# A change to a kernel

A Trainium2 kernel in raw Bass. Each change is traced through the code before it is run; then its result is given, and at the end why.

## The inputs

From the reference program:

~~~python
kernel_name = 'mk_xattn_ffn_d2_seqx_r8_838e70'
~~~

The reference program's inputs, by name, type and shape:

~~~text
x: float32 [128, 64, 128]
ctx_1024: float32 [128, 64, 128]
L0_xattn_igate_w: float32 [8, 384]
L0_xattn_igate_b: float32 [8]
L0_xattn_fgate_w: float32 [8, 384]
L0_xattn_fgate_b: float32 [8]
L0_xattn_ln_scale: float32 [128]
L0_ffn_router_w: float32 [8, 128]
L0_ffn_experts_bias: float32 [8]
L0_ffn_w1: float32 [8, 128, 256]
L0_ffn_w3: float32 [8, 128, 256]
L0_ffn_w2: float32 [8, 256, 128]
L0_ffn_sw1: float32 [1, 128, 256]
L0_ffn_sw3: float32 [1, 128, 256]
L0_ffn_sw2: float32 [1, 256, 128]
L1_xattn_Wq: float32 [128, 128]
L1_xattn_bq: float32 [128]
L1_xattn_Wk: float32 [128, 128]
L1_xattn_bk: float32 [128]
L1_xattn_Wv: float32 [128, 128]
L1_xattn_bv: float32 [128]
L1_xattn_Wp: float32 [128, 128]
L1_xattn_bp: float32 [128]
L1_ffn_w1: float32 [8, 128, 352]
L1_ffn_w3: float32 [8, 128, 352]
L1_ffn_w2: float32 [8, 352, 128]
~~~

## The kernel

This version passes the check below. Parts that the changes do not touch are left out, as marked.

~~~python
from contextlib import ExitStack
import numpy as np
import concourse.bass as bass
from concourse import mybir
F32 = mybir.dt.float32
BF16 = mybir.dt.bfloat16
F16 = mybir.dt.float16
U32 = mybir.dt.uint32
ACT = mybir.ActivationFunctionType
ALU = mybir.AluOpType
AX = mybir.AxisListType
B, S, D = 128, 64, 128
TOKENS = B * S
P = 128
TILES = 4
GROUP = TILES * P
GB = GROUP // S
GROUPS = TOKENS // GROUP
# ... lines 19 to 26 left out
MASKED = -1.0e30
A_ROW = S
# ... lines 29 to 42 left out
ONE = 1
# ... lines 44 to 47 left out
C1 = S // E1
# ... lines 49 to 92 left out
class SplitWeights:
    def __init__(self, nc, ctx, sems):
# ... lines 95 to 98 left out
        self.hi, self.lo = ([self.table[:, :, 2 * w + part, :] for w in range(3)] for part in range(2))
# ... lines 100 to 103 left out
        self.half, self.minus_half = r.sb("half", [P, 1]), r.sb("minus_half", [P, 1])
# ... lines 105 to 122 left out
    def prepare_vector(self, v, ps):
# ... lines 124 to 137 left out
        v.tensor_scalar(self.half[:, :], self.y_unscale[:, :], 0.5, None, ALU.mult)
# ... lines 139 to 152 left out
    def prepare_scalar(self, act):
        act.wait_ge(self.step, ONE + 10)
        for w in range(3):
            act.activation(self.hi[w], by_unit(self.raw[w]), ACT.Identity, scale=self.scale_of(w)).then_inc(self.fed, 1)
# ... lines 157 to 159 left out
class HeadBuffers:
# ... lines 161 to 163 left out
    def clear(self, v, blank):
# ... lines 165 to 167 left out
        for k in range(3):
            for n in range(2):
                v.memset(self.vheads[k][n * S:(n + 1) * S, :, :, n, DH1:VW1], 1.0).then_inc(blank, 1)
class LayerNorm:
# ... lines 172 to 196 left out
    def root(self, pool, n, k):
# ... lines 198 to 200 left out
        pool.tensor_scalar(self.shifted[k][:, :], self.mv[k][:, :, 1], LN_EPS, None, ALU.add).then_inc(self.shifted_done, 1)
# ... lines 202 to 234 left out
class Early:
    def __init__(self, nc, ctx):
        buf = lambda name, shape: ctx.enter_context(nc.sbuf_tensor(f"early_{name}", shape, F32))
        self.xnT, self.ctxT = buf("xnT", [D, TOKENS]), buf("ctxT", [D, TOKENS])
        self.floor = buf("floor", [P, PAIRS, H0])
def phase_gates(nc, sems, a, s, res, early, split):
    with ExitStack() as ctx:
# ... lines 242 to 261 left out
        def _(sp):
# ... lines 263 to 270 left out
            for g in range(GROUPS):
                sp.dma_start(early.ctxT[:, tokens(g)], a["ctxT"][:, tokens(g)]).then_inc(ctx_in[g], 16)
# ... lines 273 to 281 left out
        def _(v):
# ... lines 283 to 291 left out
            v.tensor_tensor(wkv[:, :], wk[:, :], wv[:, :], ALU.add).then_inc(const_in, 1)
# ... lines 293 to 298 left out
        def _(pe):
# ... lines 300 to 308 left out
            for g in range(GROUPS):
# ... lines 310 to 312 left out
                pe.matmul(psG[g % 2][0:2 * H0, :], wkv[:, :], early.ctxT[:, tokens(g)], start=True, stop=False)
# ... lines 314 to 336 left out
def phase_decay(nc, sems, a, s, split, early):
    N = H0 * S
    with ExitStack() as ctx:
# ... lines 340 to 357 left out
        def _(sp):
# ... lines 359 to 364 left out
            for n in range(NSPLIT):
                sp.wait_ge(m_done, ONE + n + 1)
                for c in range(2):
                    sp.dma_start(s["m_rows"][2 * n + c].rearrange("(b m t) -> b m t", m=HP0, t=S),
# ... lines 369 to 371 left out
        def _(v):
# ... lines 373 to 376 left out
            v.tensor_scalar(t3[:, :], t2[:, :], 1.0, None, ALU.add).then_inc(dve_done, 1)
# ... lines 378 to 380 left out
            step(v.tensor_tensor_scan(cs[:, :], keep[:, :], logf[:, :], 0.0, ALU.mult, ALU.add))
            step(v.tensor_tensor(am[:, :], ig, cs[:, :], ALU.subtract))
            def part(whole, parts, n, done):
# ... lines 384 to 387 left out
            part(am, a_parts, 0, a_done)
            part(rest, a_parts, 1, a_done)
            part(rest, a_parts, 2, a_done)
            step(v.tensor_tensor_scan(peak[:, :], drop[:, :], am[:, :], 0.0, ALU.add, ALU.max))
# ... lines 392 to 394 left out
            part(neg_peak, m_parts, 0, m_done)
            part(rest, m_parts, 1, m_done)
            part(rest, m_parts, 2, m_done)
            split.prepare_vector(v, psW)
        @block.scalar
        def _(act):
            act.wait_ge(dve_done, ONE + 1)
            act.activation(t2[:, :], t1[:, :], ACT.Exp, scale=-1.0).then_inc(act_step, 1)
# ... lines 403 to 415 left out
        def _(pe):
            pe.wait_ge(const_in, ONE + 48)
            pe.wait_ge(dve_done, ONE + 3)
            for h in range(H0):
                for b2 in range(2):
                    ins = pe.matmul(psE[b2 * S:(b2 + 1) * S, h * PAIRS:(h + 1) * PAIRS], neg_max[:, h * S:(h + 1) * S],
                                    ident[:, b2::2], start=True, stop=True)
            ins.then_inc(turned, 1)
            split.prepare_tensor(pe, psW)
def phase_mlstm(nc, sems, a, s, early, res, front, cell):
    N = H0 * S
    with ExitStack() as ctx:
        r = Room(nc, ctx, sems, "mlstm")
        qmask = r.sb("qmask", [D, HP0])
        keys = [r.sb(f"keys{k}", [D, GB, 2, S]) for k in range(2)]
        queries = [r.sb(f"queries{k}", [D, GB, HP0, S]) for k in range(2)]
# ... lines 432 to 500 left out
        def _(pe):
            def scores(g, i):
# ... lines 503 to 508 left out
                for b2 in range(2):
                    b = 2 * i + b2
                    ins = pe.matmul(psS[c][:, b2 * HP0 * S:(b2 + 1) * HP0 * S], keys[g % 2][:, b, :, :].rearrange("p n t -> p (n t)"),
                                    queries[g % 2][:, b, :, :].rearrange("p m t -> p (m t)"), start=True, stop=True)
                ins.then_inc(qk_done, 1)
            def values(g, i):
# ... lines 515 to 520 left out
                for m in range(HP0):
                    for b2 in range(2):
                        at, col = (i % 2) * H0 * VW0 + 2 * m * VW0, (b2 * HP0 + m) * S
                        ins = pe.matmul(psV[g % 2][i // 2][b2 * S:(b2 + 1) * S, at:at + 2 * VW0], cT[c][:, col:col + S],
                                        vals[g % 2][:, (2 * i + b2) * HP0 + m, :, :].rearrange("p n w -> p (n w)"), start=True, stop=True)
# ... lines 526 to 541 left out
        def _(act):
            def spread_queries(g, part):
                if g >= 2:
                    act.wait_ge(qk_done, ONE + TILES * (g - 1))
                for m in part:
                    ins = act.activation(queries[g % 2][:, :, m, :], early.xnT[:, tokens(g)].rearrange("p (b t) -> p b t", b=GB),
                                         ACT.Identity, scale=qmask[:, m:m + 1])
                if part[-1] == HP0 - 1:
# ... lines 550 to 572 left out
        def _(v):
# ... lines 574 to 582 left out
            def divide(g):
# ... lines 584 to 596 left out
                steps(v.tensor_scalar(norm[:, :, :], norm[:, :, :], CELL_EPS, None, ALU.add))
# ... lines 598 to 619 left out
class Cell:
# ... lines 621 to 642 left out
    def apply(self, act, g):
# ... lines 644 to 648 left out
        for t in range(TILES):
            ins = act.activation(self.y[k][:, t, :], self.h[k][:, t, :], ACT.Identity, bias=self.start[k][:, t:t + 1],
                                 scale=self.ln.rstd[k][:, t:t + 1])
        ins.then_inc(self.y_done, 1)
    def finish(self, pool, g):
# ... lines 654 to 658 left out
        pool.tensor_tensor(x, x, y[:, :, :], ALU.add).then_inc(self.tail_done, 1)
# ... lines 660 to 671 left out
    def next_root(self, pool, n, first, last):
        cols = slice(first * TILES, last * TILES)
        pool.wait_ge(self.next_step, ONE + 2 * last)
        pool.tensor_scalar(self.shifted[:, cols], self.res.mv[:, cols, 1], LN_EPS, None, ALU.add).then_inc(self.root_step, 1)
# ... lines 676 to 685 left out
    def __init__(self, nc, ctx, sems, a, split):
        r = self.room = Room(nc, ctx, sems, "moe_in")
        self.ident = split.ident
        self.router, self.bias, self.iota = r.sb("router", [D, E0]), r.sb("bias", [P, E0]), r.sb("iota", [P, E0])
        self.earlier, self.every = r.sb("earlier", [P, P], BF16), r.sb("every", [P, P], BF16)
        self.region, self.region8 = r.sb("region", [P, TILES * E0]), r.sb("region8", [P, E0])
        self.steps512 = r.sb("steps512", [P, GROUPS])
        self.order, self.ones8 = r.sb("order", [P, SLOT_TILES]), r.sb("ones8", [P, E0])
        self.loaded = r.sem("loaded")
        self.consts = ((self.router, a["router"]), (self.bias, a["router_b"]), (self.iota, a["iota"]),
                       (self.earlier, a["earlier"].bitcast(BF16)), (self.every, a["every"].bitcast(BF16)),
                       (self.region, a["region"]), (self.region8, a["region8"]), (self.steps512, a["steps512"]),
                       (self.order, a["order"]), (self.ones8, a["ones8"]))
    def load(self, sp):
        for dst, src in self.consts:
            sp.dma_start(whole(dst), src).then_inc(self.loaded, 16)
class Routing:
    def __init__(self, nc, ctx):
        self.x = ctx.enter_context(nc.sbuf_tensor("res_x", [P, GROUPS * TILES, D], F32))
        self.row = ctx.enter_context(nc.sbuf_tensor("res_row", [P, GROUPS * TILES, 2], U32))
        self.slot = ctx.enter_context(nc.sbuf_tensor("res_slot", [P, GROUPS * TILES, 2], U32))
        self.cw = ctx.enter_context(nc.sbuf_tensor("res_cw", [P, GROUPS * TILES, 2], F32))
        self.mv = ctx.enter_context(nc.sbuf_tensor("res_mv", [P, GROUPS * TILES, 2], F32))
# ... lines 709 to 715 stand in the diff
        region, region8, steps512, order, ones8 = front.region, front.region8, front.steps512, front.order, front.ones8
        xn = cell.xn + [r.sb(f"xn{k}", [P, TILES, D]) for k in range(2, 4)]
        xnT = [r.sb(f"xnT{k}", [D, GROUP]) for k in range(2)]
        x_hi = [r.sb(f"x_hi{k}", [D, GROUP], F16) for k in range(2)]
        x_lo = [r.sb(f"x_lo{k}", [D, GROUP], F16) for k in range(2)]
        logits, top = r.sb("logits", [P, TILES, E0]), r.sb("top", [P, TILES, 8])
        where, wheref = r.sb("where", [P, TILES, 8], U32), r.sb("wheref", [P, TILES, 2])
        chosen = r.sb("chosen", [P, GROUPS * TILES, 2, E0])
        shift, moved = r.sb("shift", [P, E0]), r.sb("moved", [P, GROUPS * TILES, 2])
        either = [r.sb(f"either{k}", [P, TILES, E0], BF16) for k in range(2)]
        before_ = [r.sb(f"before{k}", [P, E0], BF16) for k in range(2)]
        both = r.sb("both", [P, E0])
        rank, picked = r.sb("rank", [P, TILES, E0]), r.sb("picked", [P, TILES, 2, E0])
        place = r.sb("place", [P, GROUPS * TILES, 2])
        gap, tanh = r.sb("gap", [P, GROUPS * TILES]), r.sb("tanh", [P, GROUPS * TILES])
        count = r.sb("count", [P, E0])
        tiles, ends = r.sb("tiles", [P, E0]), r.sb("ends", [P, E0])
        owner, begun = r.sb("owner", [P, SLOT_TILES]), r.sb("begun", [P, SLOT_TILES])
        offset, first_row = r.sb("offset", [P, SLOT_TILES]), r.sb("first_row", [P, SLOT_TILES])
        rows, owners = r.sb("rows", [P, SLOT_TILES], U32), r.sb("owners", [P, SLOT_TILES], U32)
        tails = r.sb("tails", [P, E0], U32)
        act_g = [r.sb(f"act_g{c}", [P, GROUP]) for c in range(CH0)]
        hid = [[r.sb(f"hid{u}{c}", [P, GROUP]) for c in range(CH0)] for u in range(2)]
        past, past_tiles = (hid[0][c][:, 0:SLOT_TILES * E0].rearrange("p (j e) -> p j e", e=E0) for c in range(2))
        full = past_tiles[:, 0:GROUPS, :].rearrange("p g e -> p e g")
        h_hi = [[r.sb(f"h_hi{u}{c}", [P, GROUP], F16) for c in range(CH0)] for u in range(3)]
        h_lo = [[r.sb(f"h_lo{u}{c}", [P, GROUP], F16) for c in range(CH0)] for u in range(3)]
        wt = [r.sb(f"wt{k}", [P, 6, HID0], F16) for k in range(NW)]
        xs = [*xn, cell.y[1], r.sb("xs5", [P, TILES, D])]
        y = [*cell.h, cell.y[0]]
        psT, psRK, psKV = r.ps("psT", [P, GROUP]), r.ps("psRK", [P, 512]), r.ps("psKV", [P, 512])
        psR, psK = psRK[:, 0:P], psRK[:, P:2 * P]
        psG = [r.ps(f"psG{c}", [P, GROUP]) for c in range(CH0)]
        psU = [r.ps(f"psU{c}", [P, GROUP]) for c in range(CH0)]
        psY = r.ps("psY", [P, TILES, D])
        w_done = r.sem("w")
        blank_done, tails_done, tails_in = r.sem("blank"), r.sem("tails"), r.sem("tails_in")
        xn_done, turned, x_hi_done, x_lo_done = r.sem("xn"), r.sem("turned"), r.sem("x_hi"), r.sem("x_lo")
        routed, either_done, counted, placed = r.sem("routed"), r.sem("either"), r.sem("counted"), r.sem("placed")
        scattered = [r.pool_dma_sem(f"scattered{q}") for q in range(4)]
        up_done, silu_done, h_done = r.sem("up"), r.sem("silu"), r.sem2("h")
        hi_done, lo_done, y_done, added = r.sem2("hi"), r.sem2("lo"), r.sem("y"), r.sem("added")
        front_step, gap_done, tanh_done, map_done = r.sem("front_step"), r.sem("gap"), r.sem("tanh"), r.sem("map")
        xs_in = [r.sem(f"xs_in{k}") for k in range(NB)]
        y_out = [r.sem(f"y_out{k}") for k in range(3)]
        k_full, k_raw, v_full, v_raw, v_moved = r.sem("k_full"), r.sem("k_raw"), r.sem("v_full"), r.sem("v_raw"), r.sem("v_moved")
# ... lines 762 to 774 stand in the diff
                sp.dma_start(s["xs"][bass.ds(tail, GROUP), :].rearrange("(p t) d -> p t d", p=P), y[0][:, :, :]).then_inc(tails_in, 16)
            sp.wait_ge(map_done, ONE + 1)
            sp.wait_ge(tails_in, ONE + 16 * (E0 + 1))
            for q in range(4):
                sp.wait_ge(scattered[q], 16 * 2 * TILES * (GROUPS // 4))
            def load(j):
                b, u = j % NB, GROUPS + j
                row = sp.value_load(rows[0:1, j:j + 1], min_val=0, max_val=E0 * REGION)
                if j >= NB:
                    sp.wait_ge(turned, ONE + u - NB + 1)
                sp.dma_start(xs[b][:, :, :], s["xs"][bass.ds(row, GROUP), :].rearrange(
                    "(p t) d -> p t d", p=P)).then_inc(xs_in[b], 16)
            def store(j):
                sp.wait_ge(added, ONE + GROUPS + j + 1)
                sp.dma_start(s["ys"][j * GROUP:(j + 1) * GROUP, :].rearrange("(p t) d -> p t d", p=P),
                             y[j % 3][:, :, :]).then_inc(y_out[j % 3], 16)
            for j in range(NB - 1):
                load(j)
            for j in range(SLOT_TILES):
# ... lines 794 to 801 stand in the diff
                pool.wait_ge(placed, ONE + g + 1)
                for t in range(TILES):
                    for n in range(2):
                        at = res.row[:, g * TILES + t, n:n + 1]
                        pool.indirect_dma_start(out=s["xs"], out_offset=bass.IndirectOffsetOnAxis(ap=at, axis=0),
                                                in_=xn[g % 4][:, t, :], in_offset=None).then_inc(scattered[g % 4], 16)
            def low_part(u):
                for c in range(CH0):
                    pool.wait_ge(hi_done[c], ONE + u + 1)
                    pool.tensor_tensor(h_lo[u % 3][c][:, :], hid[u % 2][c][:, :], h_hi[u % 3][c][:, :],
                                       ALU.subtract).then_inc(lo_done[c], 1)
            cell.begin(pool, GROUPS - 1)
            pool.memset(y[0][:, :, :], 0.0).then_inc(blank_done, 1)
            cell.finish(pool, GROUPS - 2)
            cell.finish(pool, GROUPS - 1)
            for g in range(GROUPS):
                scatter(g)
                if g == 0:
                    cell.next_root(pool, 6, GROUPS - 4, GROUPS)
            for u in range(GROUPS, UNITS):
                low_part(u)
        @block.tensor
        def _(pe):
            def turn(u):
# ... lines 826 to 828 left out
                else:
                    pe.wait_ge(xs_in[j % NB], ONE + 16 * (j // NB + 1))
                pe.wait_ge(x_lo_done, ONE + u)
                for t in range(TILES):
                    src = xn[u % 4] if j < 0 else xs[j % NB]
# ... lines 834 to 841 left out
            def count_(g):
                pe.wait_ge(either_done, ONE + g + 1)
                pe.wait_ge(placed, ONE + g)
                m = either[g % 2][:, :, :].rearrange("p t e -> p (t e)")
                pe.matmul(psK[:, 0:T4], earlier[:, :], m, start=True, stop=False)
                pe.matmul(psK[:, E0:T4], every[:, :], m[:, 0:T4 - E0], start=False, stop=False)
                pe.matmul(psK[:, 2 * E0:T4], every[:, :], m[:, 0:T4 - 2 * E0], start=False, stop=False)
                pe.matmul(psK[:, 3 * E0:T4], every[:, :], m[:, 0:T4 - 3 * E0], start=False, stop=False)
                pe.matmul(psK[:, 0:T4], every[:, :], before_[g % 2][:, :].unsqueeze(1).to_broadcast([P, TILES, E0]),
                          start=False, stop=True).then_inc(counted, 1)
            def project_k(g):
                pe.wait_ge(v_raw, ONE + g)
                pe.matmul(psKV[:, :], given.wk[:, :], given.ctxT[:, (g + 1) * GROUP:(g + 2) * GROUP], start=True, stop=True).then_inc(k_full, 1)
            def project_v(g):
                pe.wait_ge(k_raw, ONE + g + 1)
                for t in range(TILES):
                    at = (g + 1) * GROUP + t * P
                    ins = pe.matmul(psKV[:, t * P:(t + 1) * P], given.ctxT[:, at:at + P], given.wv[:, :], start=True, stop=True)
                ins.then_inc(v_full, 1)
# ... lines 861 to 864 left out
            def up_weights(u, w, part, c):
                cols = slice(c * P, (c + 1) * P)
                if u >= GROUPS:
                    return wt[(u - GROUPS) % NW][:, 2 * w + part, cols]
                return sw.table[:, E0, 2 * w + part, cols]
            def down_weights(u, part, c):
                if u >= GROUPS:
                    return wt[(u - GROUPS) % NW][:, 4 + part, c * D:(c + 1) * D]
                return sw.table[:, E0, 4 + part, c * D:(c + 1) * D]
# ... lines 874 to 877 left out
                for c in range(CH0):
                    pe.wait_ge(h_done[c], ONE + u)
                    for w, ps in enumerate((psG, psU)):
                        pe.matmul(ps[c][:, :], up_weights(u, w, 0, c), x_hi[u % 2][:, :], start=True, stop=False)
                        pe.matmul(ps[c][:, :], up_weights(u, w, 0, c), x_lo[u % 2][:, :], start=False, stop=False)
                        ins = pe.matmul(ps[c][:, :], up_weights(u, w, 1, c), x_hi[u % 2][:, :], start=False, stop=True)
                    ins.then_inc(up_done, 1)
            def down(u):
                for c in range(CH0):
                    pe.wait_ge(lo_done[c], ONE + u + 1)
                pe.wait_ge(added, ONE + u)
                for t in range(TILES):
                    cols = slice(t * P, (t + 1) * P)
                    for c in range(CH0):
                        hi, lo = h_hi[u % 3][c][:, cols], h_lo[u % 3][c][:, cols]
                        pe.matmul(psY[:, t, :], hi, down_weights(u, 0, c), start=(c == 0), stop=False)
                        pe.matmul(psY[:, t, :], hi, down_weights(u, 1, c), start=False, stop=False)
                        ins = pe.matmul(psY[:, t, :], lo, down_weights(u, 0, c), start=False, stop=(c == CH0 - 1))
                ins.then_inc(y_done, 1)
            pe.wait_ge(front.loaded, ONE + 16 * len(front.consts))
            turn(0)
            route(0)
            for g in range(GROUPS):
# ... lines 901 to 906 stand in the diff
                    pe.wait_ge(given.loaded, ONE + 16 * given.count)
                if g >= AHEAD:
# ... lines 909 to 928 stand in the diff
            down(UNITS - 1)
        @block.scalar
        def _(act):
            def xT_out(u):
                act.wait_ge(turned, ONE + u + 1)
                if u < GROUPS:
                    if u >= 2:
                        act.wait_ge(routed, ONE + u - 1)
                    act.activation(xnT[u % 2][:, :], psT[:, :], ACT.Copy)
                if u >= 2:
                    act.wait_ge(up_done, ONE + CH0 * (u - 1))
                act.activation(x_hi[u % 2][:, :], psT[:, :], ACT.Copy, scale=X_SCALE).then_inc(x_hi_done, 1)
            def gate(u, c):
                act.wait_ge(up_done, ONE + CH0 * u + c + 1)
                act.wait_ge(h_done[c], ONE + u)
                act.activation(act_g[c][:, :], psG[c][:, :], ACT.Silu, scale=sw.unscale[:, 0:1]).then_inc(silu_done, 1)
            def high_part(u, c):
                act.wait_ge(h_done[c], ONE + u + 1)
                if u >= 3:
                    act.wait_ge(y_done, ONE + u - 2)
                act.activation(h_hi[u % 3][c][:, :], hid[u % 2][c][:, :], ACT.Copy).then_inc(hi_done[c], 1)
            def k_out(g):
# ... lines 951 to 964 stand in the diff
                if u + 1 < GROUPS:
                    xT_out(u + 1)
                if u > AHEAD:
                    v_out(u - 1 - AHEAD)
                gate(u, 0)
                if u:
                    high_part(u - 1, 1)
                gate(u, 1)
                high_part(u, 0)
                if u >= AHEAD:
# ... lines 975 to 985 stand in the diff
                    xT_out(u + 1)
                gate(u, 0)
                if u > GROUPS:
# ... lines 989 to 996 stand in the diff
            def normalise(g):
                if g >= 4:
                    v.wait_ge(scattered[g % 4], 16 * 2 * TILES * (g // 4))
                cell.next_apply(v, g, xn[g % 4]).then_inc(xn_done, 1)
            def low_x(u):
                v.wait_ge(x_hi_done, ONE + u + 1)
                v.scalar_tensor_tensor(out=x_lo[u % 2][:, :], in0=psT[:, :], scalar=X_SCALE, in1=x_hi[u % 2][:, :],
                                       op0=ALU.mult, op1=ALU.subtract).then_inc(x_lo_done, 1)
            def choose(g):
                k = g % 2
                v.wait_ge(routed, ONE + g + 1)
                step(v.tensor_tensor(logits[:, :, :], psR[:, 0:T4].rearrange("p (t e) -> p t e", t=TILES),
                                     bias[:, :].unsqueeze(1).to_broadcast([P, TILES, E0]), ALU.add))
                for t in range(TILES):
                    ins = v.max(top[:, t, :], logits[:, t, :])
                step(ins)
                v.tensor_tensor(gap[:, group(g)], top[:, :, 0], top[:, :, 1], ALU.subtract).then_inc(gap_done, 1)
                for t in range(TILES):
                    ins = v.max_index(where[:, t, :], top[:, t, :], logits[:, t, :])
                step(ins)
                step(v.tensor_copy(wheref[:, :, :], where[:, :, 0:2]))
                step(v.tensor_tensor(chosen[:, group(g), :, :], wheref[:, :, :].unsqueeze(3).to_broadcast([P, TILES, 2, E0]),
                                     iota[:, :].unsqueeze(1).unsqueeze(1).to_broadcast([P, TILES, 2, E0]), ALU.is_equal))
                if g >= 2:
                    v.wait_ge(counted, ONE + g - 1)
                v.tensor_tensor(either[k][:, :, :], chosen[:, group(g), 0, :], chosen[:, group(g), 1, :], ALU.add).then_inc(either_done, 1)
            def carry(g):
                k = g % 2
                v.wait_ge(either_done, ONE + g + 1)
                step(v.tensor_reduce(both[:, :], either[k][:, :, :].rearrange("p t e -> p e t"), AX.X, ALU.add))
                if g:
                    v.wait_ge(counted, ONE + g)
                return v.tensor_tensor(before_[1 - k][:, :], before_[k][:, :], both[:, :], ALU.add)
            def place_(g):
                k = g % 2
                v.wait_ge(counted, ONE + g + 1)
                step(v.tensor_tensor(rank[:, :, :], psK[:, 0:T4].rearrange("p (t e) -> p t e", t=TILES),
                                     region[:, :].rearrange("p (t e) -> p t e", t=TILES), ALU.add))
                step(v.tensor_tensor(picked[:, :, :, :], chosen[:, group(g), :, :],
                                     rank[:, :, :].unsqueeze(2).to_broadcast([P, TILES, 2, E0]), ALU.mult))
                step(v.tensor_reduce(place[:, group(g), :], picked[:, :, :, :], AX.X, ALU.add))
# ... lines 1038 to 1049 left out
            def add(g):
                v.wait_ge(y_done, ONE + g + 1)
                v.scalar_tensor_tensor(out=res.x[:, group(g), :], in0=psY[:, :, :], scalar=sw.y_unscale[:, 0:1],
                                       in1=res.x[:, group(g), :], op0=ALU.mult, op1=ALU.add).then_inc(added, 1)
# ... lines 1054 to 1057 left out
                    v.wait_ge(y_out[j % 3], ONE + 16 * (j // 3))
                v.tensor_scalar(y[j % 3][:, :, :], psY[:, :, :], sw.y_unscale[:, 0:1], None, ALU.mult).then_inc(added, 1)
            def weights_of(j):
                owner_of = v.value_load(owners[0:1, j:j + 1], min_val=0, max_val=E0)
                v.tensor_copy(wt[j % NW][:, :, :], sw.table[:, bass.ds(owner_of, 1), :, :].rearrange(
                    "p e w h -> p (e w) h")).then_inc(w_done, 1)
            def map_tiles():
                v.wait_ge(counted, ONE + GROUPS + 1)
                step(v.tensor_copy(count[:, :], psK[:, 0:E0]))
                v.tensor_tensor(tails[:, :], count[:, :], region8[:, :], ALU.add).then_inc(tails_done, 1)
                step(v.tensor_tensor(full[:, :, :], count[:, :].unsqueeze(2).to_broadcast([P, E0, GROUPS]),
                                     steps512[:, :].unsqueeze(1).to_broadcast([P, E0, GROUPS]), ALU.is_gt))
                step(v.tensor_reduce(tiles[:, :], full[:, :, :], AX.X, ALU.add))
                step(v.tensor_tensor_scan(ends[:, :], ones8[:, :], tiles[:, :], 0.0, ALU.mult, ALU.add))
                step(v.tensor_tensor(past[:, :, :], ends[:, :].unsqueeze(1).to_broadcast([P, SLOT_TILES, E0]),
                                     order[:, :].unsqueeze(2).to_broadcast([P, SLOT_TILES, E0]), ALU.is_le))
                step(v.tensor_reduce(owner[:, :], past[:, :, :], AX.X, ALU.add))
                step(v.tensor_tensor(past_tiles[:, :, :], past[:, :, :],
                                     tiles[:, :].unsqueeze(1).to_broadcast([P, SLOT_TILES, E0]), ALU.mult))
                step(v.tensor_reduce(begun[:, :], past_tiles[:, :, :], AX.X, ALU.add))
                step(v.tensor_tensor(offset[:, :], order[:, :], begun[:, :], ALU.subtract))
                step(v.tensor_scalar(offset[:, :], offset[:, :], float(GROUP), None, ALU.mult))
                step(v.scalar_tensor_tensor(out=first_row[:, :], in0=owner[:, :], scalar=float(REGION), in1=offset[:, :],
# ... lines 1081 to 1086 stand in the diff
                step(v.tensor_tensor(chosen[:, :, :, :].rearrange("p g n e -> p (g n) e"),
                                     chosen[:, :, :, :].rearrange("p g n e -> p (g n) e"),
                                     shift[:, :].unsqueeze(1).to_broadcast([P, GROUPS * TILES * 2, E0]), ALU.mult))
                step(v.tensor_reduce(moved[:, :, :], chosen[:, :, :, :], AX.X, ALU.add))
                step(v.tensor_tensor(res.slot[:, :, :], place[:, :, :], moved[:, :, :], ALU.add))
            def shares():
                v.wait_ge(tanh_done, ONE + 1)
                v.tensor_scalar(res.cw[:, :, 0], tanh[:, :], 0.5, 0.5, ALU.mult, ALU.add)
                step(v.tensor_scalar(res.cw[:, :, 1], tanh[:, :], -0.5, 0.5, ALU.mult, ALU.add))
            step(v.memset(before_[0][:, :], 0.0))
            cell.next_statistics(v, GROUPS - 3)
            low_x(0)
            v.wait_ge(front.loaded, ONE + 16 * len(front.consts))
            choose(0)
            for g in range(GROUPS):
                if g + 1 < GROUPS:
                    low_x(g + 1)
                gated(g, 0)
                gated(g, 1)
                if g < 2:
                    cell.next_statistics(v, GROUPS - 2 + g)
                if g + 2 < GROUPS:
                    normalise(g + 2)
                place_(g)
                ins = carry(g)
                if g + 1 < GROUPS:
                    step(ins)
                    choose(g + 1)
                else:
                    ins.then_inc(either_done, 1)
                low_part(g)
# ... lines 1118 to 1129 stand in the diff
                    low_x(u + 1)
                gated(u, 0)
                gated(u, 1)
                if u >= GROUPS + 2:
# ... lines 1134 to 1139 stand in the diff
class AttnInputs:
    def __init__(self, nc, ctx, sems, a, front):
        r = self.room = Room(nc, ctx, sems, "attn_in")
        self.ident, self.identb = front.ident, r.sb("identb", [P, P], BF16)
        self.wq, self.wk, self.wv, self.wp = (r.sb(n, [D, D]) for n in ("wq", "wk", "wv", "wp"))
        self.bq, self.bk, self.bvs, self.bp = r.sb("bq", [D, 1]), r.sb("bk", [D, 1]), r.sb("bvs", [D, P]), r.sb("bp", [P, D])
        self.qmask, self.kmask = r.sb("qmask", [D, 2]), r.sb("kmask", [D, 4])
        self.ctxT = r.sb("ctxT", [D, GROUP + TOKENS])
        self.loaded = r.sem("loaded")
        self.a = a
        self.consts = ((self.wq, a["wq"]), (self.wk, a["wk"]), (self.wv, a["wv"]), (self.wp, a["wp"]),
                       (self.bq, a["bq"]), (self.bk, a["bk"]), (self.bvs, a["bvs"]), (self.bp, a["bp"]),
                       (self.qmask, a["qmask"]), (self.kmask, a["kmask"]),
                       (self.identb, a["identb"].bitcast(BF16)))
        self.count = len(self.consts) + len(CTX_PARTS) - 1
    def load(self, sp):
        for dst, src in self.consts:
            sp.dma_start(whole(dst), src).then_inc(self.loaded, 16)
        for n in range(len(CTX_PARTS) - 1):
            first, last = CTX_PARTS[n] * GROUP, CTX_PARTS[n + 1] * GROUP
            sp.dma_start(self.ctxT[:, GROUP + first:GROUP + last], self.a["ctxT"][:, first:last]).then_inc(self.loaded, 16)
def phase_attention(nc, sems, a, s, hb, res, ffn, given, raw, sw, cell):
    HN, HM, HR = 2, 4, 2
    RH = D // HR
    with ExitStack() as ctx:
        r = Room(nc, ctx, sems, "attn")
        ident, identb, vraw = given.ident, given.identb, given.ctxT
        wq, wp, bq, bk, bvs, bp = given.wq, given.wp, given.bq, given.bk, given.bvs, given.bp
        qmask, kmask = given.qmask, given.kmask
# ... lines 1169 to 1171 left out
        QUARTER, KEYS = HR * HM * P, GB * HM * S
# ... lines 1173 to 1179 left out
        queries = [r.sb(f"queries{q}", [D, GB, HN, S]) for q in range(3)]
        last = 2 * QUARTER + 4 * GROUP
        keys = [spare[:, last:last + KEYS].rearrange("p (b m t) -> p b m t", b=GB, m=HM), *(r.sb(f"keys{q}", [D, GB, HM, S]) for q in range(1, 3))]
# ... lines 1183 to 1229 left out
        def _(pool):
# ... lines 1231 to 1238 left out
            def add_bias(g):
                pool.wait_ge(xn_done, ONE + g + 1)
                pool.tensor_tensor(res.x[:, group(g), :], res.x[:, group(g), :], bias[:, :].unsqueeze(1).to_broadcast([P, TILES, D]),
                                   ALU.add).then_inc(xb_done, 1)
# ... lines 1243 to 1267 left out
        def _(pe):
# ... lines 1269 to 1278 left out
            def plain(g, i):
# ... lines 1280 to 1285 left out
                for b2 in range(2):
                    b = 2 * i + b2
                    for rr in range(HR):
                        rows = slice(rr * RH, (rr + 1) * RH)
                        ins = pe.matmul(bank[:, rr * 512 + b2 * HM * S:rr * 512 + (b2 + 1) * HM * S],
# ... lines 1291 to 1297 left out
            def scores(g, i):
                pe.wait_ge(shift_done, ONE + g + 1)
                pe.wait_ge(prob_done, ONE + 4 * g + i)
                for b2 in range(2):
                    b = 2 * i + b2
                    for mp in range(HM // 2):
                        for rr in range(HR):
                            rows = slice(rr * RH, (rr + 1) * RH)
                            at = rr * 512 + (b2 * HM // 2 + mp) * P
                            pe.matmul(psT[:, at:at + P], keys[g % 3][rows, b, 2 * mp:2 * mp + 2, :].rearrange("p m t -> p (m t)"),
                                      queries[g % 3][rows, b, :, :].rearrange("p n t -> p (n t)"), start=True, stop=False)
                        for rr in range(HR):
                            rows = slice(rr * RH, (rr + 1) * RH)
                            at = rr * 512 + (b2 * HM // 2 + mp) * P
                            ins = pe.matmul(psT[:, at:at + P], sel[rows, b, mp, :], shift[rows, :], start=False, stop=True)
                ins.then_inc(scores_done, 1)
            def values(g, i):
# ... lines 1315 to 1319 left out
                for at in range(HP1):
                    rr, n, mp = at // 4, at // 2 % 2, at % 2
                    for b2 in range(2):
                        ins = pe.matmul(psO[i % 2][b2 * S:(b2 + 1) * S, at * 2 * VW1:(at + 1) * 2 * VW1],
                                        probT[i % 2][:, rr, b2, mp, n * S:(n + 1) * S],
                                        vheads[g % 3][:, 2 * i + b2, at, :, :].rearrange("p n w -> p (n w)"), start=True, stop=True)
# ... lines 1326 to 1382 left out
        def _(act):
            def tokens(g):
                return slice(g * GROUP, (g + 1) * GROUP)
            def k_out(g):
                if g >= 3:
                    act.wait_ge(scores_done, ONE + 4 * (g - 2))
                for m in range(HM):
                    ins = act.activation(keys[g % 3][:, :, m, :], raw[:, tokens(g)].rearrange("p (b t) -> p b t", b=GB), ACT.Identity,
                                         bias=kbias[:, m:m + 1], scale=kmask[:, m:m + 1])
                ins.then_inc(k_done, 1)
# ... lines 1393 to 1395 left out
            def q_out(g):
# ... lines 1397 to 1399 left out
                for n in range(HN):
                    ins = act.activation(queries[g % 3][:, :, n, :], psF[:, :].rearrange("p (b t) -> p b t", b=GB), ACT.Identity,
                                         bias=qbias[:, n:n + 1], scale=qmask[:, n:n + 1])
                ins.then_inc(q_done, 1)
            def v_out(g):
                if g >= 3:
                    act.wait_ge(values_done, ONE + 4 * (g - 2))
                for half in range(2):
                    rows = slice(half * S, (half + 1) * S)
                    ins = act.activation(vheads[g % 3][rows, :, :, half, 0:DH1],
                                         vraw[rows, tokens(g)].rearrange("p (b m w) -> p b m w", b=GB, m=HP1), ACT.Copy)
                ins.then_inc(v_done, 1)
# ... lines 1412 to 1421 left out
            for g in range(2):
                k_out(g)
            act.wait_ge(blank, ONE + 9)
            for g in range(2):
                v_out(g)
# ... lines 1427 to 1429 left out
            for g in range(LAST):
# ... lines 1431 to 1433 left out
                if two:
                    k_out(g + 2)
# ... lines 1436 to 1447 left out
                if two:
                    v_out(g + 2)
        @block.vector
        def _(v):
            def combine(g):
                x, pick = res.x[:, group(g), :], picks[g % 2]
                v.wait_ge(picks_in[g % 2], 16 * 2 * TILES * (g // 2 + 1))
                for t in range(TILES):
                    ins = v.scalar_tensor_tensor(out=x[:, t, :], in0=pick[0][:, t, :], scalar=res.cw[:, g * TILES + t, 0:1],
                                                 in1=x[:, t, :], op0=ALU.mult, op1=ALU.add)
                ins.then_inc(sum_step, 1)
                v.wait_ge(sum_step, ONE + g + 1)
                for t in range(TILES):
                    ins = v.scalar_tensor_tensor(out=x[:, t, :], in0=pick[1][:, t, :], scalar=res.cw[:, g * TILES + t, 1:2],
                                                 in1=x[:, t, :], op0=ALU.mult, op1=ALU.add)
# ... lines 1463 to 1475 left out
            def split_peak(g):
                v.wait_ge(peak_done, ONE + 4 * g + 4)
                v.wait_ge(turned, ONE + g)
                left = peak[:, :, :, :]
                v.tensor_scalar(parts[:, :, 0, :, :], left, -1.0, None, ALU.mult).then_inc(parts_step, 1)
                v.wait_ge(parts_step, ONE + g + 1)
                v.scalar_tensor_tensor(out=parts[:, :, 1, :, :], in0=left, scalar=-1.0, in1=parts[:, :, 0, :, :],
# ... lines 1483 to 1498 left out
            def out_(g):
# ... lines 1500 to 1503 left out
                v.tensor_tensor(out[g % 2][:, :, :], psB[:, :].rearrange("p (t d) -> p t d", t=TILES), res.x[:, group(g), :],
                                ALU.add).then_inc(out_done, 1)
# ... lines 1506 to 1510 left out
            v.tensor_tensor(bias[:, :], psB[:, 0:D], bp[:, :], ALU.add).then_inc(const_step, 1)
# ... lines 1512 to 1560 left out
FFN_ORDER = (0, 2, 1) + tuple(range(3, 2 * E1))
def unit_rows(dram, p, h):
    e, half = FFN_ORDER[p] // 2, FFN_ORDER[p] % 2
    rows = dram.rearrange("(b s) d -> b s d", s=S)
    return rows[half * S:(half + 1) * S, e * C1 + h * TILES:e * C1 + (h + 1) * TILES, :]
class Ffn:
# ... lines 1567 to 1583 left out
    def load(self, sp, s, p):
        for h in range(2):
            sp.dma_start(self.x[p % 4][h * S:(h + 1) * S, :, :], unit_rows(s["x3"], p, h)).then_inc(self.x_in[p % 4], 16)
# ... lines 1587 to 1598 left out
def phase_ffn(nc, sems, a, s, early, x3_stored, spare):
    UNITS = 2 * E1
    NC = len(CHUNKS1)
    with ExitStack() as ctx:
# ... lines 1603 to 1617 left out
        def _(sp):
            def store(p):
                sp.wait_ge(out_done, ONE + p + 1)
                for h in range(2):
                    sp.dma_start(unit_rows(s["out"], p, h), out[p % 2][h * S:(h + 1) * S, :, :]).then_inc(stored[p % 2], 16)
# ... lines 1623 to 1642 left out
        def _(pe):
# ... lines 1644 to 1656 left out
            def down(p):
                w = FFN_ORDER[p] // 2 % 3
                pe.wait_ge(h_done, ONE + NC * (p + 1))
                pe.wait_ge(out_done, ONE + p)
                for t in range(TILES):
                    for c, (f, m) in enumerate(CHUNKS1):
                        ins = pe.matmul(psY[:, t, :], hT[p % 2][c][0:m, t * P:(t + 1) * P], w2[w][0:m, c, :],
                                        start=(c == 0), stop=(c == NC - 1))
                ins.then_inc(y_done, 1)
            turn(0)
            for p in range(UNITS):
# ... lines 1668 to 1672 left out
                if p:
                    down(p - 1)
# ... lines 1675 to 1677 left out
            down(UNITS - 1)
# ... lines 1679 to 1699 left out
        def _(v):
# ... lines 1701 to 1706 left out
            def out_(p):
# ... lines 1708 to 1710 left out
                v.tensor_tensor(out[p % 2][:, :, :], psY[:, :, :], x[p % 4][:, :, :], ALU.add).then_inc(out_done, 1)
# ... lines 1712 to 1722 left out
SCRATCH = {
    "gates": ([B, 2 * H0, S], F32),
    "m_rows": ([NSPLIT * 2, B * HP0 * S], BF16),
# ... lines 1726 to 1730 left out
def build(nc, a, out):
# ... lines 1732 to 1734 left out
    with ExitStack() as shared:
# ... lines 1736 to 1748 left out
        given = AttnInputs(nc, shared, sems, a, front)
        raw = shared.enter_context(nc.sbuf_tensor("raw_keys", [D, TOKENS], F32))
        phase_moe(nc, sems, a, s, split, res, front, given, raw, cell)
        heads = HeadBuffers(nc, shared, sems)
        ffn = Ffn(nc, shared, sems, cell, front, raw)
        x3_stored = phase_attention(nc, sems, a, s, heads, res, ffn, given, raw, split, cell)
# ... lines 1755 to 1759 left out
def layouts(i):
# ... lines 1761 to 1766 left out
    values = ctx.reshape(B, S, HP0, 2, DH0).transpose(3, 1, 0, 2, 4)
    padded = np.zeros((2, S, B, HP0, 2, VW0), np.float32)
# ... lines 1769 to 1771 left out
    t = np.arange(S)
    pair_of = np.repeat(np.arange(2 * HP0), S)
    keys = np.zeros((DECAY_PAD, GROUP), np.float32)
    keys[0:S] = np.tile(np.eye(S), (1, 2 * TILES))
    keys[M_ROW:DECAY_ROWS] = np.tile(np.repeat(np.eye(2), S, 1), (NSPLIT, TILES))
    queries = np.zeros((DECAY_PAD, TILES, H0 * S), np.float32)
    queries[0:S] = np.where(t[:, None] <= np.tile(t, H0)[None], 0.0, MASKED)[:, None, :]
# ... lines 1779 to 1785 left out
    sel = ((of_b[:, None, None, None] == np.arange(GB)[None, :, None, None]) &
           (of_m[:, None, None, None] == (2 * np.arange(2)[:, None] + np.arange(P)[None] // S)[None, None]))
    f2 = np.zeros((E1, len(CHUNKS1) * P, D), np.float32)
    f2[:, 0:FF1] = i["L1_ffn_w2"]
    return {
        "x": i["x"].reshape(TOKENS, D),
        "ctxT": ctx.T,
        "values": padded.reshape(P, B * HP0, 2, VW0), "keys0": np.where(odd, ctx.T.reshape(D, B, 1, S), np.float32(0)),
# ... lines 1794 to 1823 left out
def kernel(**inputs):
# ... lines 1825 to 1834 left out
    return got.reshape(B, S, D)
~~~

## The check

Each version is built for the chip and then run in the instruction-level simulator with its race detector on. The run must end, and the outputs must be finite and agree with the reference within bounds. A version can fail by a data race, a semaphore race, a deadlock, NaN or inf, wrong values, a read of memory that it has not written, or a refusal by the build. The simulator fills memory that was never written with NaN and refuses most reads of bytes that still belong to an earlier tile. The race detector takes semaphore waits and drains, with what follows from them, as order. Queue order serves between TensorE's matmuls and transposes, except in the row-tile case below; on another engine it does not order a compute instruction's write after an earlier compute instruction's read, whatever the distance. It also counts as data races, when nothing orders them, two engines on one PSUM bank and 32-partition quadrant, reads included; two matmuls from different row tiles of one tiling mode into one bank and quadrant; and two Pool instructions in which different Q7 cores both read or both write the same 16 partitions, the cores being counted from each operand's start partition. A wait on an engine's compute instruction covers its earlier compute instructions. Most reads of SBUF or PSUM bytes last written under another tensor's name are refused, padding included.

## Change 1, to the kernel above

~~~diff
--- before.py
+++ after.py
@@ -709,7 +709,7 @@
 def phase_moe(nc, sems, a, s, sw, res, front, given, raw, cell):
     T4 = TILES * E0
     UNITS = GROUPS + SLOT_TILES
-    NB, NW, AHEAD = 6, 4, 4
+    NB, NW, AHEAD = 6, 4, 2
     with ExitStack() as ctx:
         r = Room(nc, ctx, sems, "moe")
         ident, router, bias, iota, earlier, every = front.ident, front.router, front.bias, front.iota, front.earlier, front.every
@@ -762,13 +762,25 @@
         block = ctx.enter_context(nc.Block())
         def group(g):
             return slice(g * TILES, (g + 1) * TILES)
+        LATE = GROUPS + 3 * AHEAD + 2
+        def left_at(u):
+            return GROUPS - AHEAD + (u - GROUPS - 1) // 2 if u > GROUPS else GROUPS, (u - GROUPS - 1) % 2
         @block.sync
         def _(sp):
             r.start_at_one(sp)
+            def move_values(g):
+                sp.wait_ge(v_raw, ONE + g + 1)
+                sp.wait_ge(v_moved, ONE + 16 * 4 * g)
+                staged, final = (given.ctxT[:, n * GROUP:(n + 1) * GROUP].rearrange("p (t n c) -> p t n c", t=TILES, n=2) for n in (g + 1, g))
+                for b2 in range(2):
+                    for half in range(2):
+                        sp.dma_start(final[half * S:(half + 1) * S, :, b2, :], staged[b2 * S:(b2 + 1) * S, :, half, :]).then_inc(v_moved, 16)
             given.room.start_at_one(sp)
             given.load(sp)
             sp.wait_ge(blank_done, ONE + 1)
             sp.dma_start(s["xs"][E0 * REGION:SLOT_ROWS, :].rearrange("(p t) d -> p t d", p=P), y[0][:, :, :]).then_inc(tails_in, 16)
+            for g in range(GROUPS - AHEAD - 1):
+                move_values(g)
             sp.wait_ge(tails_done, ONE + 1)
             for e in range(E0):
                 tail = sp.value_load(tails[0:1, e:e + 1], min_val=0, max_val=E0 * REGION - GROUP)
@@ -794,8 +806,11 @@
                 if j + NB - 1 < SLOT_TILES:
                     load(j + NB - 1)
                 store(j)
+                if j <= 2 * AHEAD and j % 2 == 0:
+                    move_values(GROUPS - AHEAD - 1 + j // 2)
             for b in range(3):
                 sp.wait_ge(y_out[b], ONE + 16 * len(range(b, SLOT_TILES, 3)))
+            sp.wait_ge(v_moved, ONE + 16 * 4 * GROUPS)
         @block.gpsimd
         def _(pool):
             def scatter(g):
@@ -901,6 +916,7 @@
                 if g + 1 < GROUPS:
                     turn(g + 1)
                 up(g)
+                count_(g)
                 if g + 1 < GROUPS:
                     route(g + 1)
                 if g == AHEAD:
@@ -909,20 +925,19 @@
                     project_k(g - AHEAD)
                 if g >= 2:
                     down(g - 2)
-                count_(g)
                 if g >= AHEAD:
                     project_v(g - AHEAD)
             total()
-            for g in range(GROUPS - AHEAD, GROUPS):
-                project_k(g)
-                if g >= GROUPS - 2:
-                    down(g)
-                project_v(g)
+            down(GROUPS - 2)
+            down(GROUPS - 1)
             turn(GROUPS)
             for u in range(GROUPS, UNITS):
                 if u + 1 < UNITS:
                     turn(u + 1)
                 up(u)
+                left, part = left_at(u)
+                if left < GROUPS:
+                    (project_v if part else project_k)(left)
                 if u >= GROUPS + 2:
                     down(u - 2)
             down(UNITS - 2)
@@ -951,14 +966,8 @@
                 act.wait_ge(k_full, ONE + g + 1)
                 act.activation(raw[:, g * GROUP:(g + 1) * GROUP], psKV[:, :], ACT.Copy).then_inc(k_raw, 1)
             def v_out(g):
-                staged, final = (given.ctxT[:, n * GROUP:(n + 1) * GROUP].rearrange("p (t n c) -> p t n c", t=TILES, n=2) for n in (g + 1, g))
                 act.wait_ge(v_full, ONE + g + 1)
                 act.activation(given.ctxT[:, (g + 1) * GROUP:(g + 2) * GROUP], psKV[:, :], ACT.Copy).then_inc(v_raw, 1)
-                act.wait_ge(v_raw, ONE + g + 1)
-                act.wait_ge(v_moved, ONE + 16 * 4 * g)
-                for b2 in range(2):
-                    for half in range(2):
-                        act.dma_start(final[half * S:(half + 1) * S, :, b2, :], staged[b2 * S:(b2 + 1) * S, :, half, :]).then_inc(v_moved, 16)
             xT_out(0)
             cell.apply(act, GROUPS - 1)
             for u in range(GROUPS):
@@ -975,11 +984,6 @@
                     k_out(u - AHEAD)
             v_out(GROUPS - 1 - AHEAD)
             high_part(GROUPS - 1, 1)
-            for g in range(GROUPS - AHEAD, GROUPS):
-                k_out(g)
-                v_out(g)
-            act.wait_ge(gap_done, ONE + GROUPS)
-            act.activation(tanh[:, :], gap[:, :], ACT.Tanh, scale=0.5).then_inc(tanh_done, 1)
             xT_out(GROUPS)
             for u in range(GROUPS, UNITS):
                 if u + 1 < UNITS:
@@ -989,8 +993,13 @@
                     high_part(u - 1, 1)
                 gate(u, 1)
                 high_part(u, 0)
+                left, part = left_at(u)
+                if left < GROUPS:
+                    (v_out if part else k_out)(left)
+                if u == LATE:
+                    act.wait_ge(gap_done, ONE + GROUPS)
+                    act.activation(tanh[:, :], gap[:, :], ACT.Tanh, scale=0.5).then_inc(tanh_done, 1)
             high_part(UNITS - 1, 1)
-            act.wait_ge(v_moved, ONE + 16 * 4 * GROUPS)
         @block.vector
         def _(v):
             step = Steps(v, front_step)
@@ -1081,6 +1090,7 @@
                                             op0=ALU.mult, op1=ALU.add))
                 v.tensor_copy(owners[:, :], owner[:, :])
                 v.tensor_scalar(rows[:, :], first_row[:, :], float(E0 * REGION), None, ALU.min).then_inc(map_done, 1)
+            def find_slots():
                 step(v.tensor_tensor(shift[:, :], ends[:, :], tiles[:, :], ALU.subtract))
                 step(v.scalar_tensor_tensor(out=shift[:, :], in0=shift[:, :], scalar=float(GROUP), in1=region8[:, :],
                                             op0=ALU.mult, op1=ALU.subtract))
@@ -1118,12 +1128,11 @@
                 if g >= 2:
                     add(g - 2)
             map_tiles()
-            add(GROUPS - 2)
-            add(GROUPS - 1)
-            shares()
             v.wait_ge(map_done, ONE + 1)
             weights_of(0)
             weights_of(1)
+            add(GROUPS - 2)
+            add(GROUPS - 1)
             low_x(GROUPS)
             for u in range(GROUPS, UNITS):
                 if u + 1 < UNITS:
@@ -1134,6 +1143,10 @@
                     y_out_(u - 2)
                 if u + 2 < UNITS:
                     weights_of(u + 2 - GROUPS)
+                if u == LATE:
+                    shares()
+                if u == LATE + 3:
+                    find_slots()
             y_out_(UNITS - 2)
             y_out_(UNITS - 1)
 CTX_PARTS = (0, 2, 6, 11, GROUPS)
~~~

### Trace

1. Hunks in order.
 - `AHEAD` goes from 4 to 2. This shifts which group `project_k`, `project_v`, `k_out` and `v_out` handle in each trip (bank psKV).
 - `LATE` and `left_at` are new. The value moves go from the scalar queue to sync as `move_values` (given.ctxT, v_raw, v_moved). The last moves are spread over the slot loop, and the final v_moved wait is now on sync.
 - On PE, `count_(g)` moves ahead of `route(g + 1)` and `down(g - 2)` (psK and psR, both in bank psRK). Leftover projections go into the unit loop, and `down(14)`, `down(15)` follow `total()`.
 - On scalar, the DMAs leave `v_out`, leftovers go into the unit loop, and tanh moves to u == LATE.
 - On vector, `find_slots` is split from `map_tiles`. Two `add` calls move behind `weights_of`, and `shares` and `find_slots` run late.

2. Constants: TOKENS = 8192, GROUP = 512, GROUPS = 16. LATE = 16 + 6 + 2 = 24. SLOT_TILES is in left-out lines. It must hold the routed rows, 2 * 8192 / 512 = 32 tiles at least, so UNITS is at least 48 and u = 24 and u = 27 both occur.

3. Does `left_at` cover each leftover group once? The conditional binds to the first tuple element only.
 - u = 16 gives 16, skipped.
 - u = 17 gives (14, 0), u = 18 gives (14, 1), u = 19 gives (15, 0), u = 20 gives (15, 1).
 - u = 21 gives 16, skipped.
 
 The main loop handles groups 0 to 13 for g = 2 to 15. On scalar, `v_out(u - 3)` covers 0 to 12 and `v_out(GROUPS - 1 - AHEAD)` is 13. All sixteen are covered once.

4. Are the moves complete, and can sync block itself?
 - `range(GROUPS - AHEAD - 1)` gives 0 to 12. Then j = 0, 2, 4 give 13, 14, 15.
 - Moves 0 to 12 wait v_raw up to ONE + 13, met by scalar's trip u = 15. That trip needs no tail DMA and no slot load.
 - Move 14 comes after `store(2)`, and `v_out(14)` sits in unit 18. Move 15 comes after `store(4)`, and `v_out(15)` sits in unit 20. By then sync has issued loads up to j = 7 and j = 9, so both units have their inputs.
 
 No cycle appears here.

5. Are the moved bytes ordered? Move g reads ctxT slot g + 1, written by `v_out(g)`, after `sp.wait_ge(v_raw, ONE + g + 1)`. It writes slot g, which move g - 1 read. `sp.wait_ge(v_moved, ONE + 16 * 4 * g)` demands the full count of all four earlier DMAs, which the Trainium skill's DMA page names as the only value that means the data has landed. The trailing wait for 16 * 4 * 16 keeps the last move inside the block. These pairs are ordered.

6. psKV alternation: `project_k(g)` waits `v_raw, ONE + g`, `project_v(g)` waits `k_raw, ONE + g + 1`, and scalar reads behind k_full and v_full. Unit 17 needs v_raw 15, given by `v_out(13)` ahead of scalar's unit loop. This bank remains ordered.

7. The PE reorder concerns one bank: `psR, psK = psRK[:, 0:P], psRK[:, P:2 * P]`, with psRK being [P, 512] fp32, or 2 KiB. Vector reads psR in `choose` and psK in `place_`. First, can `count_(g)` meet `choose(g)`? `pe.wait_ge(either_done, ONE + g + 1)` follows the psR read of `choose(g)`, which completes in a step before either_done rises. `placed, ONE + g` covers `place_(g - 1)`. So `count_` itself is guarded.

8. Next, can `route(g + 1)` meet `place_(g)`? At g = 0 the new PE order is turn(1), up(0), count_(0), route(1). `count_(0)` ends with `.then_inc(counted, 1)`, so counted reaches ONE + 1. Vector, after `gated(0, 1)` and `normalise(2)`, passes `v.wait_ge(counted, ONE + g + 1)` and reads `psK[:, 0:T4]` in all four quadrants. PE goes straight on to `route(1)`, which produces the psR columns that `choose(1)` reads after `routed, ONE + 2`. Nothing printed makes PE wait between `count_(0)` and `route(1)`.

9. The body of `route` is left out, so could an unseen wait there close this? Its lines are unchanged, and before the change `route(g + 1)` stood ahead of `count_(g)` on PE. `place_(g)` needs counted ONE + g + 1, which only `count_(g)` supplies. A wait inside `route(g + 1)` for `place_(g)`, or for anything behind it, would have deadlocked the passing version. At most it can wait for `choose(g)`, which follows `place_(g - 1)`. That sufficed in the old order and falls one group short in the new one.

10. Could the order hold the other way, route before place? `place_(g)` waits only on counted, raised by an instruction ahead of `route(g + 1)`. A wait on `count_` covers earlier PE work, not later work. The earlier vector waits in that trip concern work such as up(g), silu and scatters, none of which follows `route(g + 1)`. The pair is therefore unordered both ways. Disjoint columns do not help: the Trainium skill's PSUM page says a TensorE write and a VectorE read in one bank and quadrant collide wherever in the bank they fall. The check counts it as a data race. A middle trip, g = 7, repeats it with route(8) against place_(7). At g = 15 no route follows.

11. Remaining vector moves.
 - `down(15)` waits added ONE + 15, from `add(14)`, behind `map_tiles` and two `weights_of`. These need `total()`, which PE issues before both downs, so there is no cycle.
 - `past` overlays hid[0]. `total()` follows `project_v(13)`, which waits for `k_out(13)`, behind `high_part(14, 1)` on scalar.
 - `find_slots` reads ends, tiles, chosen and place, and no printed later line overwrites them.
 - tanh at unit 24 waits gap_done 16, long met. `shares` waits for it, and scalar's unit 24 needs nothing of vector later than `gated(24)`, which vector issues ahead of `shares`.

12. Weighing: the sync moves, the leftover projections and the late vector work stand up. The fault is the `count_` hoist, which leaves `route(g + 1)` writing bank psRK while `place_(g)` reads it, from group 0 on. No deadlock is found ahead of it. The forecast is a data race reported on the psRK bank.

Verdict before the run: it fails with a data race (chance of passing: 5 in 100).

### Result

The version failed with a data race.

~~~text
PsumBankConflict: PSUM bank conflict (core 0): DVE READ(moe_psRK) and the earlier PE WRITE(moe_psRK) both use PSUM bank 1, partitions 0-31, and nothing orders them: the earlier instruction is PE instruction #852 and engine DVE is only synchronized with PE instructions through #848.
Prior Instruction I-5245 :  PE Matmult out=[dt.float32@moe_psRK_set+24:[[512, 128], [1, 8]]] in=[dt.float32@moe_in_router_set:[[8, 128], [1, 8]], dt.float32@moe_xnT1_set+384:[[512, 128], [1, 128]]] start_tensor_calc=True stop_tensor_calc=True tile_size=(128, 128) tile_position=(0, 0)  update:S[moe_routed]++1
Current Instruction I-9185 : DVE TensorTensor wait:S[moe_counted]>=2 out=[dt.float32@moe_rank_set:[[32, 128], [1, 32]]] in=[dt.float32@moe_psRK_set+128:[[512, 128], [1, 32]], dt.float32@moe_in_region_set:[[32, 128], [1, 32]]] op=AluOpType.add  update:S[moe_front_step]++1
~~~

## Trying a fix

Steps 8 and 9 found this: PE #852, updating `moe_routed` and reading `moe_xnT1`, is `route(1)`; the DVE read waiting for `moe_counted` 2 is `place_(0)`, synchronized only through #848. `count_(g)` must again follow `route(g + 1)`; it can stay ahead of `down(g - 2)`.

~~~diff
--- before.py
+++ after.py
@@ -917,7 +917,7 @@
                     turn(g + 1)
                 up(g)
-                count_(g)
                 if g + 1 < GROUPS:
                     route(g + 1)
+                count_(g)
                 if g == AHEAD:
                     pe.wait_ge(given.loaded, ONE + 16 * given.count)
~~~

With `route(g + 1)` ahead of `count_(g)`, the wait of `place_(g)` for `counted` covers the earlier PE write as well. The waits of `count_(g)` need only vector's trip g - 1, which nothing after it on PE feeds, so standing before `down(g - 2)` should bring no deadlock. Semaphore counts stay. The main risk is a fault in the late unit-loop work that this early stop hid; the trace found none. Chance of passing: 87 in 100.

The patched version passed the check.

The run bears out the cure. Only the hoist over `route` is given up; the patched version was not run on a chip. "Must again follow" is too strong: a wait for `place_(g)` before `route(g + 1)` would likely do. "Only vector's trip g - 1" fails at g = 0, where `choose(0)` precedes the loop; the raise of `placed` is left out.

## Why change 1 failed

A wait on a TensorE compute instruction covers earlier TensorE compute work, never later work. Before the change `route(g + 1)` stood ahead of `count_(g)`, so the `counted` wait protected `place_(g)` from both. That an unordered write and read in one bank and quadrant is a fault comes from the check and from the Trainium skill's PSUM page, which reports PSUM_COLLISION and mostly wrong read data as measured, so on a chip too the read can go wrong when the accesses overlap (not run).

The trace in hindsight. The forecast was right. Steps 8 to 10 decided it, and their conclusions hold. Two details are incomplete: by the argument of step 9, `route(g + 1)` could also wait for vector work between `choose(g)` and `place_(g)`, such as `low_x(g + 1)`, which would not protect `place_(g)`; and step 10 leaves out the wait of `low_x(g + 1)` for `x_hi_done`, which rests on `turn(g + 1)`, ahead of `route(g + 1)`. Step 9 rests on the left-out body of `route`, but argues soundly: a wait there for `place_(g)` would have deadlocked the old order, and the failing run settles that doubt. The patched version also bears out the closings of steps 4, 5, 6 and 11 in the simulator: the value moves, `psKV` and the late vector work raised nothing. Step 2 took a lower bound for the left-out SLOT_TILES, which was enough.

To carry over. When instructions on TensorE are reordered, list every tensor slice that shares a PSUM bank and 32-partition quadrant, and check, for each access there by another engine, that waits or drains order every TensorE write there either before the access or after it. A wait on a TensorE compute instruction covers that instruction and the compute instructions ahead of it; a write behind it must itself be held until the access is done, or the accessing engine must have waited for that write too.
